# A change to a kernel

A Trainium2 kernel in Tile for eight cores. Each change is traced through the code before it is run; then its result is given, and at the end why.

## The inputs

From the reference program:

~~~python
kernel_name = 'mk_adaln_ffn_d1_seqx_r4_00b0e8'
~~~

The reference program's inputs, by name, type and shape, before any split over the cores:

~~~text
x: bfloat16 [32, 64, 1024]
cond_128: bfloat16 [32, 128]
fside_S_0: bfloat16 [64]
L0_cond_weight: bfloat16 [64, 16, 9]
L0_cond_c_weight: bfloat16 [64, 128]
L0_ffn_W: bfloat16 [1024, 1024]
L0_ffn_b: bfloat16 [1024]
L0_ffn_A: bfloat16 [4, 8, 1024]
L0_ffn_Bm: bfloat16 [4, 1024, 8]
L0_ffn_Wr: bfloat16 [4, 1024]
~~~

## The kernel

This version passes the check below.

~~~python
import numpy as np
import ml_dtypes
import concourse.bass as bass
from concourse import mybir
from concourse.libnrt import (
    PhysicalAddress,
    get_dma_mask_from_physical,
    logical_to_physical_core_id,
)
BF = mybir.dt.bfloat16
F32 = mybir.dt.float32
ACTF = mybir.ActivationFunctionType
ALU = mybir.AluOpType
AX = mybir.AxisListType
POOL = mybir.EngineType.Pool
SP = mybir.EngineType.SP
L = 1024
LB = 1032
GROUPS = [list(range(8))]
NARM = 256
CW = 256
def input_shard_spec():
    pair = ("core_a", "core_b")
    every = ("core_a", "core_b", "hbm")
    return {
        "x": (pair, None, None),
        "cond_128": (every, None),
        "L0_ffn_W": ("hbm", None),
        "L0_ffn_b": ("hbm",),
        "L0_ffn_Bm": (None, "hbm", None),
    }
def route(arm, rank):
    dst = logical_to_physical_core_id(
        arm.logical - arm.logical % 8 + rank, arm.node_id_4, trn_type="TRN2")
    pa = PhysicalAddress.from_phys(dst)
    return dict(pid=pa.pnc, routing_id=pa.rid,
                dma_engine_mask=get_dma_mask_from_physical(arm.pa.phys, dst))
def kernel(tc, ins, outs):
    nc = tc.nc
    x, cond, side = ins["x"], ins["cond_128"], ins["fside_S_0"]
    cw, ccw = ins["L0_cond_weight"], ins["L0_cond_c_weight"]
    W, b, A, Bm, Wr = (ins["L0_ffn_" + k] for k in ("W", "b", "A", "Bm", "Wr"))
    out = outs[0]
    consts = np.zeros((128, 164), dtype=np.float32)
    consts[:, :128] = np.eye(128)
    for p in range(64):
        consts[p, 128 + p // 16] = 1.0
        consts[p, 132 + p % 32] = 1.0
    ctab = nc.inline_tensor(consts.astype(ml_dtypes.bfloat16), name="ctab")
    with tc.tile_pool(name="sb", bufs=1) as sb, \
            tc.tile_pool(name="ps", bufs=1, space=bass.MemoryType.PSUM) as ps:
        cst = sb.tile([128, 164], BF, name="cst")
        wn = sb.tile([64, 144], BF, name="wn")
        xs = [sb.tile([128, 2, LB], BF, name=f"xs{t}") for t in range(2)]
        xr = [sb.tile([128, 2, 512], BF, name=f"xr{s}") for s in range(2)]
        sm = sb.tile([128, 128], BF, name="sm")
        srow = sb.tile([1, 64], BF, name="srow")
        ga_n = sb.tile([36, L], BF, name="ga_n")
        b_n = sb.tile([128, 4, 4, 8], BF, name="b_n")
        bt = sb.tile([33, 512], BF, name="bt")
        wnat = [sb.tile([128, 2, L], BF, name=f"wnat{i}") for i in range(2)]
        wz = sb.tile([128, 512], BF, name="wz")
        nc.vector.memset(wz[:], 0.0)
        for t in range(2):
            nc.vector.memset(xs[t][:, :, 0:4], 0.0)
            nc.vector.memset(xs[t][:, :, 1027:1032], 0.0)
        nc.scalar.preload_act_table(ACTF.Exp)
        nc.scalar.dma_start(out=wn[:], in_=cw.rearrange("o c k -> o (c k)"))
        nc.scalar.dma_start(out=cst[:], in_=ctab[:, :])
        for arm in tc.SwitchCoreId([POOL, SP], n=NARM):
            h = arm.logical % 2
            def load_x(eng, t, gp, s):
                q = gp * 64 + s * 32
                n0 = 4 * h + 2 * t
                eng.dma_start(
                    out=xs[t][q:q + 32, :, 4 - s:1028 - s],
                    in_=x[n0:n0 + 2, gp * 32:gp * 32 + 32, :].rearrange("n c l -> c n l"))
            def load_w(i):
                nc.sync.dma_start(
                    out=wnat[i][:],
                    in_=W[i * 256:(i + 1) * 256, :].rearrange("(a p) l -> p a l", p=128))
            load_x(nc.sync, 0, 0, 0)
            load_x(nc.gpsimd, 0, 1, 0)
            load_x(nc.sync, 0, 0, 1)
            load_x(nc.gpsimd, 0, 1, 1)
            load_w(0)
            load_x(nc.sync, 1, 0, 0)
            load_x(nc.gpsimd, 1, 1, 0)
            load_x(nc.sync, 1, 0, 1)
            load_x(nc.gpsimd, 1, 1, 1)
            load_w(1)
            for s in range(2):
                g = h ^ s
                nc.sync.dma_start(
                    out=xr[s][:],
                    in_=x[4 * g:4 * g + 4, :, h * 512:(h + 1) * 512]
                    .rearrange("(t n) c l -> (n c) t l", t=2))
        nc.gpsimd.dma_start(out=sm[0:64, :], in_=ccw[:, :])
        nc.gpsimd.dma_start(out=sm[64:68, :], in_=cond[:, :])
        nc.gpsimd.dma_start(out=srow[:], in_=side.rearrange("(a c) -> a c", a=1))
        nc.gpsimd.dma_start(out=ga_n[0:32, :], in_=A.rearrange("e r i -> (e r) i"))
        nc.gpsimd.dma_start(out=ga_n[32:36, :], in_=Wr[:, :])
        nc.gpsimd.dma_start(out=b_n[:], in_=Bm.rearrange("e (p j) r -> p e j r", j=4))
        nc.gpsimd.dma_start(out=bt[32:33, :], in_=b.rearrange("(a c) -> a c", a=1))
        ident = cst[:, 0:128]
        pwarm = ps.tile([128, 512], F32, name="pwarm", tag="po", bufs=2)
        for i in range(7):
            nc.tensor.matmul(pwarm[:], wz[:, 0:128], wz[:], start=True, stop=True)
        wexp = sb.tile([64, 2, 11, 32], BF, name="wexp")
        mk32 = sb.tile([64, 4], F32, name="mk32")
        nc.vector.memset(wexp[:, :, 0], 0.0)
        nc.vector.memset(wexp[:, :, 10], 0.0)
        nc.vector.tensor_copy(mk32[:], cst[0:64, 128:132])
        wv = wn[:].rearrange("o (c k) -> o k c", k=9)
        for g in range(4):
            dst = wexp[:, g // 2, 1:10, (g % 2) * 16:(g % 2) * 16 + 16]
            if g % 2 == 0:
                nc.vector.tensor_scalar(
                    out=dst, in0=wv, scalar1=mk32[:, g:g + 1], scalar2=None, op0=ALU.mult)
            else:
                nc.scalar.activation(dst, wv, ACTF.Copy, scale=mk32[:, g:g + 1])
        pw = ps.tile([128, 10, 32], F32, name="pw", tag="pt", bufs=2)
        for gp in range(2):
            for d in range(10):
                nc.tensor.matmul(
                    pw[gp * 64:gp * 64 + 64, d, :],
                    wexp[:, gp, d:d + 2, :].rearrange("o s c -> o (s c)"),
                    cst[0:64, 132:164], start=True, stop=True)
        t2 = sb.tile([128, 6, 4, 32], BF, name="t2")
        for r in range(4):
            m0 = r // 2
            d0 = 1 - r % 2
            src = pw[:, d0:d0 + 9:2, :]
            if r % 2 == 0:
                nc.vector.tensor_copy(t2[:, m0:m0 + 5, r, :], src)
            else:
                nc.scalar.copy(t2[:, m0:m0 + 5, r, :], src)
        smT = sb.tile([128, 68], BF, name="smT")
        pm = ps.tile([128, 68], BF, name="pm", tag="pt", bufs=2)
        nc.tensor.transpose(pm[:], sm[0:68, :], cst[0:68, 0:68])
        nc.vector.tensor_copy(smT[:], pm[:])
        condb = sb.tile([128, 4, 128], BF, name="condb")
        nc.vector.tensor_copy(
            condb[:], smT[:, 64:68].unsqueeze(2).to_broadcast([128, 4, 128]))
        ones = sb.tile([1, 128], BF, name="ones")
        nc.vector.memset(ones[:], 1.0)
        pb = ps.tile([128, 4, 64], F32, name="pb", tag="pt", bufs=2)
        for n in range(4):
            nc.tensor.matmul(pb[:, n, :], condb[:, n, :], smT[:, 0:64], start=True, stop=False)
            nc.tensor.matmul(pb[:, n, :], ones[:], srow[:], start=False, stop=True)
        beta = sb.tile([128, 4, 2, 32], F32, name="beta")
        nc.vector.tensor_copy(beta[:].rearrange("p n g c -> p n (g c)"), pb[:])
        yT = [sb.tile([128, 8, 2, 2, 32], BF, name=f"yT{t}") for t in range(2)]
        yS = [sb.tile([128, 8, 128], BF, name=f"yS{t}") for t in range(2)]
        prT = [sb.tile([33, 128], BF, name=f"prT{t}") for t in range(2)]
        prS = [sb.tile([33, 128], BF, name=f"prS{t}") for t in range(2)]
        for t in range(2):
            nc.vector.memset(prT[t][32:33], 1.0)
            nc.vector.memset(prS[t][32:33], 1.0)
        gaT = sb.tile([128, 8, 36], BF, name="gaT")
        WT = sb.tile([128, 8, 4, 128], BF, name="WT")
        NCH = 512 // CW
        recv = [sb.tile([128, 8, CW], BF, name=f"rv{k}") for k in range(4 * NCH)]
        def conv(t):
            for hh in range(2):
                pc = [ps.tile([128, 4, 2, 32], F32, name=f"pc{gp}", tag=f"pc{gp}", bufs=2)
                      for gp in range(2)]
                for n in range(2):
                    for m in (1, 2, 3, 4, 0, 5):
                        for gp in range(2):
                            r0, r1 = (0, 2) if m == 0 else (2, 4) if m == 5 else (0, 4)
                            o = 512 * hh + 2 * m
                            nc.tensor.matmul(
                                pc[gp][:, r0:r1, n, :],
                                xs[t][gp * 64:gp * 64 + 64, n, o:o + 509:4],
                                t2[gp * 64:gp * 64 + 64, m, r0:r1, :],
                                start=(m == 1), stop=(m == 5), skip_group_check=True)
                for gp in range(2):
                    nc.vector.tensor_tensor(
                        out=yT[t][:, 4 * hh:4 * hh + 4, :, gp, :], in0=pc[gp][:],
                        in1=beta[:, 2 * t:2 * t + 2, gp, :].unsqueeze(1)
                        .to_broadcast([128, 4, 2, 32]),
                        op=ALU.add)
        def pos(kt):
            o = 512 * (kt // 4) + kt % 4
            return slice(o, o + 509, 4)
        def wtrans(ot):
            pt = ps.tile([128, 8, 128], BF, name="ptw", tag="pt", bufs=2)
            for kt in range(8):
                nc.tensor.transpose(pt[:, kt, :], wnat[ot // 2][:, ot % 2, pos(kt)], ident)
            nc.scalar.copy(WT[:, :, ot, :], pt[:])
        def lora_weights():
            pg = ps.tile([128, 8, 36], BF, name="pg", tag="pt", bufs=2)
            for kt in range(8):
                nc.tensor.transpose(pg[:, kt, :], ga_n[:, pos(kt)], cst[0:36, 0:36])
            nc.vector.tensor_copy(gaT[:], pg[:])
            b_p = sb.tile([128, 4, 4, 8], BF, name="b_p")
            nc.gpsimd.tensor_copy(b_p[:], b_n[:].rearrange("p e j r -> p j e r"))
            pbt = ps.tile([32, 4, 128], BF, name="pbt", tag="pt", bufs=2)
            for j in range(4):
                nc.tensor.transpose(
                    pbt[:, j, :], b_p[:, j].rearrange("p e r -> p (e r)"), ident)
            nc.scalar.copy(bt[0:32, :].rearrange("k (p j) -> k j p", j=4), pbt[:])
        def ycol(t, kt):
            return yT[t][:, kt].rearrange("p n g c -> p (n g c)")
        def gates(t):
            pg = ps.tile([128, 36], F32, name="pgt", tag="pt", bufs=2)
            for kt in range(8):
                nc.tensor.matmul(pg[:], ycol(t, kt), gaT[:, kt, :], start=(kt == 0), stop=(kt == 7))
            gs = sb.tile([128, 36], F32, name=f"gs{t}")
            nc.vector.tensor_copy(gs[:], pg[:])
            nmx = sb.tile([128, 1], F32, name=f"nmx{t}")
            nc.vector.tensor_reduce(out=nmx[:], in_=gs[:, 32:36], axis=AX.X, op=ALU.max, negate=True)
            ex = sb.tile([128, 4], F32, name=f"ex{t}")
            sme = sb.tile([128, 1], F32, name=f"sme{t}")
            nc.scalar.activation(ex[:], gs[:, 32:36], ACTF.Exp, bias=nmx[:], accum_out=sme[:])
            rs = sb.tile([128, 1], F32, name=f"rs{t}")
            nc.vector.reciprocal(rs[:], sme[:])
            gt = sb.tile([128, 4], F32, name=f"gt{t}")
            nc.vector.tensor_scalar(
                out=gt[:], in0=ex[:], scalar1=rs[:], scalar2=2.0, op0=ALU.mult, op1=ALU.mult)
            pr = sb.tile([128, 4, 8], BF, name=f"pr{t}")
            nc.vector.tensor_tensor(
                out=pr[:], in0=gs[:, 0:32].rearrange("p (e r) -> p e r", e=4),
                in1=gt[:].unsqueeze(2).to_broadcast([128, 4, 8]), op=ALU.mult)
            ppt = ps.tile([32, 128], BF, name="ppt", tag="pt", bufs=2)
            nc.tensor.transpose(ppt[:], pr[:].rearrange("p e r -> p (e r)"), ident)
            nc.vector.tensor_copy(prT[t][0:32], ppt[:])
        def ffn(k):
            tl, c = divmod(k, NCH)
            t, s = tl // 2, tl % 2
            po = ps.tile([128, CW], F32, name="po", tag="po", bufs=2)
            q = CW // 128
            for kt in range(8):
                nc.tensor.matmul(
                    po[:], yS[t][:, kt, :] if s else ycol(t, kt),
                    WT[:, kt, c * q:(c + 1) * q, :].rearrange("p a c -> p (a c)"),
                    start=(kt == 0), stop=False)
            nc.tensor.matmul(
                po[:], (prS if s else prT)[t][:], bt[:, c * CW:(c + 1) * CW],
                start=False, stop=True)
            nc.vector.tensor_tensor(
                out=recv[k][:, 0, :], in0=po[:], in1=xr[s][:, t, c * CW:(c + 1) * CW], op=ALU.add)
        ov = out.rearrange("(p g t n) c l -> (n c) p g t l", g=2, t=2, n=2)
        with tc.collective(
            replica_groups=GROUPS, sems=4 + 4 * NCH,
            shared_outs=[t_[:] for t_ in (*yS, *prS, *recv)],
        ) as cc:
            def swap(t):
                for arm in tc.SwitchCoreId([POOL], n=NARM):
                    to = route(arm, arm.logical % 8 ^ 1)
                    cc.remote_dma(
                        yS[t][:], yT[t][:].rearrange("p k n g c -> p k (n g c)"),
                        remote_sem=cc.sems[2 * t], **to)
                    cc.remote_dma(
                        prS[t][0:32], prT[t][0:32], remote_sem=cc.sems[2 * t + 1], **to)
                cc.wait_inc(cc.sems[2 * t], 16, acquire=[yS[t][:]])
                cc.wait_inc(cc.sems[2 * t + 1], 16, acquire=[prS[t][:]])
            def gather(ks):
                for arm in tc.SwitchCoreId([POOL, SP], n=NARM):
                    rank = arm.logical % 8
                    if rank == 0:
                        cc.wait_entry_barrier(synchronizes=[])
                    for k in ks:
                        tl, c = divmod(k, NCH)
                        t, s = tl // 2, tl % 2
                        sem = cc.sems[4 + k]
                        if rank == 0:
                            cc.wait_inc(sem, 80, acquire=[recv[k][:]])
                            for h in range(2):
                                o = h * 512 + c * CW
                                nc.sync.dma_start(
                                    out=ov[:, :, h ^ s, t, o:o + CW],
                                    in_=recv[k][:, h:8:2, :])
                        else:
                            cc.remote_dma(
                                recv[k][:, rank, :], recv[k][:, 0, :], remote_sem=sem,
                                **route(arm, 0))
            conv(0)
            wtrans(0)
            wtrans(1)
            lora_weights()
            gates(0)
            swap(0)
            own0 = list(range(NCH))
            ffn(0)
            wtrans(2)
            wtrans(3)
            ffn(1)
            gather(own0)
            conv(1)
            gates(1)
            swap(1)
            rest = list(range(NCH, 4 * NCH))
            for k in rest:
                ffn(k)
            gather(rest)
~~~

## The check

Each version is built for the chip and then run in the instruction-level simulator with its race detector on. The run must end, and the outputs must be finite and agree with the reference within bounds. A version can fail by a data race, a semaphore race, a deadlock, NaN or inf, wrong values, a read of memory that it has not written, or a refusal by the build. The simulator fills memory that was never written with NaN and refuses most reads of bytes that still belong to an earlier tile. Tile gives a tile its slot at its first write; tiles of one tag take their slots in the order in which the code first writes them, while other ready work may be reordered; a deadlock over slots is found when the kernel is built.

## Change 1, to the kernel above

~~~diff
--- before.py
+++ after.py
@@ -36,6 +36,9 @@
     return dict(pid=pa.pnc, routing_id=pa.rid,
                 dma_engine_mask=get_dma_mask_from_physical(arm.pa.phys, dst))
 def kernel(tc, ins, outs):
+    with tc.manual_schedule():
+        build(tc, ins, outs)
+def build(tc, ins, outs):
     nc = tc.nc
     x, cond, side = ins["x"], ins["cond_128"], ins["fside_S_0"]
     cw, ccw = ins["L0_cond_weight"], ins["L0_cond_c_weight"]
@@ -53,63 +56,72 @@
         wn = sb.tile([64, 144], BF, name="wn")
         xs = [sb.tile([128, 2, LB], BF, name=f"xs{t}") for t in range(2)]
         xr = [sb.tile([128, 2, 512], BF, name=f"xr{s}") for s in range(2)]
-        sm = sb.tile([128, 128], BF, name="sm")
-        srow = sb.tile([1, 64], BF, name="srow")
+        sm = sb.tile([64, 128], BF, name="sm")
+        cnd = sb.tile([4, 128], BF, name="cnd")
+        srow = sb.tile([128, 64], BF, name="srow")
+        ones = sb.tile([128, 128], BF, name="ones")
         ga_n = sb.tile([36, L], BF, name="ga_n")
         b_n = sb.tile([128, 4, 4, 8], BF, name="b_n")
-        bt = sb.tile([33, 512], BF, name="bt")
-        wnat = [sb.tile([128, 2, L], BF, name=f"wnat{i}") for i in range(2)]
-        wz = sb.tile([128, 512], BF, name="wz")
+        bt = sb.tile([128, 512], BF, name="bt")
+        wnat = [sb.tile([128, L], BF, name=f"wnat{i}") for i in range(4)]
+        wz = sb.tile([128, 256], BF, name="wz")
+        wexp = sb.tile([64, 2, 11, 32], BF, name="wexp")
+        mk32 = sb.tile([64, 4], F32, name="mk32")
+        prp = [sb.tile([128, 128], BF, name=f"prp{i}") for i in range(4)]
+        nc.scalar.dma_start(out=wn[:], in_=cw.rearrange("o c k -> o (c k)"))
+        nc.scalar.preload_act_table(ACTF.Exp)
+        nc.gpsimd.dma_start(out=cst[:], in_=ctab[:, :])
+        nc.gpsimd.dma_start(out=sm[:], in_=ccw[:, :])
+        nc.gpsimd.dma_start(out=cnd[:], in_=cond[:, :])
         nc.vector.memset(wz[:], 0.0)
         for t in range(2):
             nc.vector.memset(xs[t][:, :, 0:4], 0.0)
-            nc.vector.memset(xs[t][:, :, 1027:1032], 0.0)
-        nc.scalar.preload_act_table(ACTF.Exp)
-        nc.scalar.dma_start(out=wn[:], in_=cw.rearrange("o c k -> o (c k)"))
-        nc.scalar.dma_start(out=cst[:], in_=ctab[:, :])
+            nc.vector.memset(xs[t][:, :, 1027:LB], 0.0)
+        nc.vector.memset(srow[:], 0.0)
+        nc.vector.memset(ones[:], 1.0)
+        nc.gpsimd.dma_start(out=srow[0:1, :], in_=side.rearrange("(a c) -> a c", a=1))
+        nc.gpsimd.dma_start(out=ga_n[0:32, :], in_=A.rearrange("e r i -> (e r) i"))
+        nc.gpsimd.dma_start(out=ga_n[32:36, :], in_=Wr[:, :])
+        nc.vector.memset(wexp[:, :, 0], 0.0)
+        nc.vector.memset(wexp[:, :, 10], 0.0)
+        nc.vector.memset(bt[:], 0.0)
+        for i in range(4):
+            nc.vector.memset(prp[i][:, 32:128], 0.0)
+            nc.vector.memset(prp[i][:, 32:33], 1.0)
         for arm in tc.SwitchCoreId([POOL, SP], n=NARM):
             h = arm.logical % 2
-            def load_x(eng, t, gp, s):
-                q = gp * 64 + s * 32
-                n0 = 4 * h + 2 * t
+            def load_x(eng, t, n, gp):
+                src = x[4 * h + 2 * t + n, gp * 32:gp * 32 + 32, :]
                 eng.dma_start(
-                    out=xs[t][q:q + 32, :, 4 - s:1028 - s],
-                    in_=x[n0:n0 + 2, gp * 32:gp * 32 + 32, :].rearrange("n c l -> c n l"))
+                    out=xs[t][gp * 64:gp * 64 + 64, n, 4:1027],
+                    in_=bass.AP(tensor=src.tensor, offset=src.offset,
+                                ap=[[1, 2], [L, 32], [1, L - 1]]))
             def load_w(i):
-                nc.sync.dma_start(
-                    out=wnat[i][:],
-                    in_=W[i * 256:(i + 1) * 256, :].rearrange("(a p) l -> p a l", p=128))
-            load_x(nc.sync, 0, 0, 0)
-            load_x(nc.gpsimd, 0, 1, 0)
-            load_x(nc.sync, 0, 0, 1)
-            load_x(nc.gpsimd, 0, 1, 1)
-            load_w(0)
-            load_x(nc.sync, 1, 0, 0)
-            load_x(nc.gpsimd, 1, 1, 0)
-            load_x(nc.sync, 1, 0, 1)
-            load_x(nc.gpsimd, 1, 1, 1)
-            load_w(1)
-            for s in range(2):
+                nc.sync.dma_start(out=wnat[i][:], in_=W[i * 128:(i + 1) * 128, :])
+            def load_r(s):
                 g = h ^ s
                 nc.sync.dma_start(
                     out=xr[s][:],
                     in_=x[4 * g:4 * g + 4, :, h * 512:(h + 1) * 512]
                     .rearrange("(t n) c l -> (n c) t l", t=2))
-        nc.gpsimd.dma_start(out=sm[0:64, :], in_=ccw[:, :])
-        nc.gpsimd.dma_start(out=sm[64:68, :], in_=cond[:, :])
-        nc.gpsimd.dma_start(out=srow[:], in_=side.rearrange("(a c) -> a c", a=1))
-        nc.gpsimd.dma_start(out=ga_n[0:32, :], in_=A.rearrange("e r i -> (e r) i"))
-        nc.gpsimd.dma_start(out=ga_n[32:36, :], in_=Wr[:, :])
+            for n in range(2):
+                for gp in range(2):
+                    load_x(nc.sync, 0, n, gp)
+                    load_x(nc.gpsimd, 1, n, gp)
+            load_w(0)
+            load_w(1)
+            load_r(0)
+            load_r(1)
+            load_w(2)
+            load_w(3)
         nc.gpsimd.dma_start(out=b_n[:], in_=Bm.rearrange("e (p j) r -> p e j r", j=4))
         nc.gpsimd.dma_start(out=bt[32:33, :], in_=b.rearrange("(a c) -> a c", a=1))
         ident = cst[:, 0:128]
-        pwarm = ps.tile([128, 512], F32, name="pwarm", tag="po", bufs=2)
-        for i in range(7):
-            nc.tensor.matmul(pwarm[:], wz[:, 0:128], wz[:], start=True, stop=True)
-        wexp = sb.tile([64, 2, 11, 32], BF, name="wexp")
-        mk32 = sb.tile([64, 4], F32, name="mk32")
-        nc.vector.memset(wexp[:, :, 0], 0.0)
-        nc.vector.memset(wexp[:, :, 10], 0.0)
+        def warm(n):
+            pwarm = ps.tile([128, 256], F32, name="pwarm", tag="po", bufs=3)
+            for i in range(n):
+                nc.tensor.matmul(pwarm[:], wz[:, 0:128], wz[:], start=True, stop=True)
+        warm(12)
         nc.vector.tensor_copy(mk32[:], cst[0:64, 128:132])
         wv = wn[:].rearrange("o (c k) -> o k c", k=9)
         for g in range(4):
@@ -137,161 +149,174 @@
                 nc.scalar.copy(t2[:, m0:m0 + 5, r, :], src)
         smT = sb.tile([128, 68], BF, name="smT")
         pm = ps.tile([128, 68], BF, name="pm", tag="pt", bufs=2)
-        nc.tensor.transpose(pm[:], sm[0:68, :], cst[0:68, 0:68])
-        nc.vector.tensor_copy(smT[:], pm[:])
+        nc.tensor.transpose(pm[:, 64:68], cnd[:], cst[0:4, 0:4])
+        nc.tensor.transpose(pm[:, 0:64], sm[:], cst[0:64, 0:64])
         condb = sb.tile([128, 4, 128], BF, name="condb")
-        nc.vector.tensor_copy(
-            condb[:], smT[:, 64:68].unsqueeze(2).to_broadcast([128, 4, 128]))
-        ones = sb.tile([1, 128], BF, name="ones")
-        nc.vector.memset(ones[:], 1.0)
-        pb = ps.tile([128, 4, 64], F32, name="pb", tag="pt", bufs=2)
-        for n in range(4):
-            nc.tensor.matmul(pb[:, n, :], condb[:, n, :], smT[:, 0:64], start=True, stop=False)
-            nc.tensor.matmul(pb[:, n, :], ones[:], srow[:], start=False, stop=True)
+        nc.scalar.copy(condb[:], pm[:, 64:68].unsqueeze(2).to_broadcast([128, 4, 128]))
+        nc.vector.tensor_copy(smT[:, 0:64], pm[:, 0:64])
+        def bias():
+            pb = ps.tile([128, 4, 64], F32, name="pb", tag="pt", bufs=2)
+            for n in range(4):
+                nc.tensor.matmul(pb[:, n, :], condb[:, n, :], smT[:, 0:64], start=True, stop=False)
+                nc.tensor.matmul(pb[:, n, :], ones[:], srow[:], start=False, stop=True)
+            nc.vector.tensor_copy(beta[:].rearrange("p n g c -> p n (g c)"), pb[:])
         beta = sb.tile([128, 4, 2, 32], F32, name="beta")
-        nc.vector.tensor_copy(beta[:].rearrange("p n g c -> p n (g c)"), pb[:])
         yT = [sb.tile([128, 8, 2, 2, 32], BF, name=f"yT{t}") for t in range(2)]
         yS = [sb.tile([128, 8, 128], BF, name=f"yS{t}") for t in range(2)]
-        prT = [sb.tile([33, 128], BF, name=f"prT{t}") for t in range(2)]
-        prS = [sb.tile([33, 128], BF, name=f"prS{t}") for t in range(2)]
-        for t in range(2):
-            nc.vector.memset(prT[t][32:33], 1.0)
-            nc.vector.memset(prS[t][32:33], 1.0)
+        prT = [sb.tile([128, 128], BF, name=f"prT{i}") for i in range(4)]
         gaT = sb.tile([128, 8, 36], BF, name="gaT")
         WT = sb.tile([128, 8, 4, 128], BF, name="WT")
-        NCH = 512 // CW
-        recv = [sb.tile([128, 8, CW], BF, name=f"rv{k}") for k in range(4 * NCH)]
-        def conv(t):
-            for hh in range(2):
-                pc = [ps.tile([128, 4, 2, 32], F32, name=f"pc{gp}", tag=f"pc{gp}", bufs=2)
-                      for gp in range(2)]
-                for n in range(2):
-                    for m in (1, 2, 3, 4, 0, 5):
-                        for gp in range(2):
-                            r0, r1 = (0, 2) if m == 0 else (2, 4) if m == 5 else (0, 4)
-                            o = 512 * hh + 2 * m
-                            nc.tensor.matmul(
-                                pc[gp][:, r0:r1, n, :],
-                                xs[t][gp * 64:gp * 64 + 64, n, o:o + 509:4],
-                                t2[gp * 64:gp * 64 + 64, m, r0:r1, :],
-                                start=(m == 1), stop=(m == 5), skip_group_check=True)
-                for gp in range(2):
-                    nc.vector.tensor_tensor(
-                        out=yT[t][:, 4 * hh:4 * hh + 4, :, gp, :], in0=pc[gp][:],
-                        in1=beta[:, 2 * t:2 * t + 2, gp, :].unsqueeze(1)
-                        .to_broadcast([128, 4, 2, 32]),
-                        op=ALU.add)
+        recv = [sb.tile([128, 8, CW], BF, name=f"rv{k}") for k in range(8)]
+        pcs = {}
+        def conv_half(t, hh):
+            if hh == 0:
+                pcs[t] = [ps.tile([128, 2, 4, 2, 32], F32, name=f"pc{gp}", tag=f"pc{gp}", bufs=1)
+                          for gp in range(2)]
+            pc = [p_[:, hh] for p_ in pcs[t]]
+            for n in range(2):
+                for m in (1, 2, 3, 4, 0, 5):
+                    for gp in range(2):
+                        r0, r1 = (0, 2) if m == 0 else (2, 4) if m == 5 else (0, 4)
+                        o = 512 * hh + 2 * m
+                        nc.tensor.matmul(
+                            pc[gp][:, r0:r1, n, :],
+                            xs[t][gp * 64:gp * 64 + 64, n, o:o + 509:4],
+                            t2[gp * 64:gp * 64 + 64, m, r0:r1, :],
+                            start=(m == 1), stop=(m == 5), skip_group_check=True)
+            return pc
+        def conv_evac(t, hh, pc):
+            for gp in range(2):
+                nc.vector.tensor_tensor(
+                    out=yT[t][:, 4 * hh:4 * hh + 4, :, gp, :], in0=pc[gp],
+                    in1=beta[:, 2 * t:2 * t + 2, gp, :].unsqueeze(1)
+                    .to_broadcast([128, 4, 2, 32]),
+                    op=ALU.add)
         def pos(kt):
             o = 512 * (kt // 4) + kt % 4
             return slice(o, o + 509, 4)
-        def wtrans(ot):
+        def wtrans(ot, split):
             pt = ps.tile([128, 8, 128], BF, name="ptw", tag="pt", bufs=2)
             for kt in range(8):
-                nc.tensor.transpose(pt[:, kt, :], wnat[ot // 2][:, ot % 2, pos(kt)], ident)
-            nc.scalar.copy(WT[:, :, ot, :], pt[:])
-        def lora_weights():
-            pg = ps.tile([128, 8, 36], BF, name="pg", tag="pt", bufs=2)
+                nc.tensor.transpose(pt[:, kt, :], wnat[ot][:, pos(kt)], ident)
+            nc.scalar.copy(WT[:, 0:split, ot, :], pt[:, 0:split])
+            if split < 8:
+                nc.vector.tensor_copy(WT[:, split:8, ot, :], pt[:, split:8])
+        def router_weights():
+            pg = ps.tile([128, 8, 36], BF, name="pga", tag="pt", bufs=2)
             for kt in range(8):
                 nc.tensor.transpose(pg[:, kt, :], ga_n[:, pos(kt)], cst[0:36, 0:36])
-            nc.vector.tensor_copy(gaT[:], pg[:])
+            nc.scalar.copy(gaT[:], pg[:])
+        def lora_weights():
             b_p = sb.tile([128, 4, 4, 8], BF, name="b_p")
             nc.gpsimd.tensor_copy(b_p[:], b_n[:].rearrange("p e j r -> p j e r"))
-            pbt = ps.tile([32, 4, 128], BF, name="pbt", tag="pt", bufs=2)
+            pbt = ps.tile([128, 128], BF, name="pbt", tag="pt", bufs=2)
+            nc.tensor.transpose(pbt[:], b_p[:].rearrange("p j e r -> p (j e r)"), ident)
+            btv = bt[0:32, :].rearrange("k (p j) -> k j p", j=4)
             for j in range(4):
-                nc.tensor.transpose(
-                    pbt[:, j, :], b_p[:, j].rearrange("p e r -> p (e r)"), ident)
-            nc.scalar.copy(bt[0:32, :].rearrange("k (p j) -> k j p", j=4), pbt[:])
-        def ycol(t, kt):
-            return yT[t][:, kt].rearrange("p n g c -> p (n g c)")
-        def gates(t):
-            pg = ps.tile([128, 36], F32, name="pgt", tag="pt", bufs=2)
+                nc.scalar.activation(btv[:, j], pbt[32 * j:32 * j + 32, :], ACTF.Copy, scale=2.0)
+        def ycol(tl, kt):
+            t = tl // 2
+            return yS[t][:, kt, :] if tl % 2 else yT[t][:, kt].rearrange("p n g c -> p (n g c)")
+        def gates(tl):
+            pg = ps.tile([128, 36], F32, name="pgt", tag="pg", bufs=1)
             for kt in range(8):
-                nc.tensor.matmul(pg[:], ycol(t, kt), gaT[:, kt, :], start=(kt == 0), stop=(kt == 7))
-            gs = sb.tile([128, 36], F32, name=f"gs{t}")
-            nc.vector.tensor_copy(gs[:], pg[:])
-            nmx = sb.tile([128, 1], F32, name=f"nmx{t}")
-            nc.vector.tensor_reduce(out=nmx[:], in_=gs[:, 32:36], axis=AX.X, op=ALU.max, negate=True)
-            ex = sb.tile([128, 4], F32, name=f"ex{t}")
-            sme = sb.tile([128, 1], F32, name=f"sme{t}")
-            nc.scalar.activation(ex[:], gs[:, 32:36], ACTF.Exp, bias=nmx[:], accum_out=sme[:])
-            rs = sb.tile([128, 1], F32, name=f"rs{t}")
+                nc.tensor.matmul(pg[:], ycol(tl, kt), gaT[:, kt, :], start=(kt == 0), stop=(kt == 7))
+            nmx = sb.tile([128, 1], F32, name=f"nmx{tl}")
+            nc.vector.tensor_reduce(out=nmx[:], in_=pg[:, 32:36], axis=AX.X, op=ALU.max, negate=True)
+            ex = sb.tile([128, 4], F32, name=f"ex{tl}")
+            sme = sb.tile([128, 1], F32, name=f"sme{tl}")
+            nc.scalar.activation(ex[:], pg[:, 32:36], ACTF.Exp, bias=nmx[:], accum_out=sme[:])
+            rs = sb.tile([128, 1], F32, name=f"rs{tl}")
             nc.vector.reciprocal(rs[:], sme[:])
-            gt = sb.tile([128, 4], F32, name=f"gt{t}")
-            nc.vector.tensor_scalar(
-                out=gt[:], in0=ex[:], scalar1=rs[:], scalar2=2.0, op0=ALU.mult, op1=ALU.mult)
-            pr = sb.tile([128, 4, 8], BF, name=f"pr{t}")
-            nc.vector.tensor_tensor(
-                out=pr[:], in0=gs[:, 0:32].rearrange("p (e r) -> p e r", e=4),
-                in1=gt[:].unsqueeze(2).to_broadcast([128, 4, 8]), op=ALU.mult)
-            ppt = ps.tile([32, 128], BF, name="ppt", tag="pt", bufs=2)
-            nc.tensor.transpose(ppt[:], pr[:].rearrange("p e r -> p (e r)"), ident)
-            nc.vector.tensor_copy(prT[t][0:32], ppt[:])
-        def ffn(k):
-            tl, c = divmod(k, NCH)
-            t, s = tl // 2, tl % 2
-            po = ps.tile([128, CW], F32, name="po", tag="po", bufs=2)
-            q = CW // 128
+            nc.vector.scalar_tensor_tensor(
+                out=prp[tl][:, 0:32].rearrange("p (e r) -> p e r", e=4),
+                in0=pg[:, 0:32].rearrange("p (e r) -> p e r", e=4), scalar=rs[:],
+                in1=ex[:].unsqueeze(2).to_broadcast([128, 4, 8]), op0=ALU.mult, op1=ALU.mult)
+        def ptrans(tl):
+            ppt = ps.tile([128, 128], BF, name="ppt", tag="pt", bufs=2)
+            nc.tensor.transpose(ppt[:], prp[tl][:], ident)
+            nc.vector.tensor_copy(prT[tl][:], ppt[:])
+        pos_ = {}
+        def base(k):
+            tl, c = k % 4, k // 4
+            po = pos_[k] = ps.tile([128, CW], F32, name="po", tag="po", bufs=3)
             for kt in range(8):
                 nc.tensor.matmul(
-                    po[:], yS[t][:, kt, :] if s else ycol(t, kt),
-                    WT[:, kt, c * q:(c + 1) * q, :].rearrange("p a c -> p (a c)"),
+                    po[:], ycol(tl, kt),
+                    WT[:, kt, c * 2:(c + 1) * 2, :].rearrange("p a c -> p (a c)"),
                     start=(kt == 0), stop=False)
+        def fin(k):
+            tl, c = k % 4, k // 4
+            po = pos_.pop(k)
             nc.tensor.matmul(
-                po[:], (prS if s else prT)[t][:], bt[:, c * CW:(c + 1) * CW],
-                start=False, stop=True)
+                po[:], prT[tl][:], bt[:, c * CW:(c + 1) * CW], start=False, stop=True)
             nc.vector.tensor_tensor(
-                out=recv[k][:, 0, :], in0=po[:], in1=xr[s][:, t, c * CW:(c + 1) * CW], op=ALU.add)
+                out=recv[k][:, 0, :], in0=po[:],
+                in1=xr[tl % 2][:, tl // 2, c * CW:(c + 1) * CW], op=ALU.add)
         ov = out.rearrange("(p g t n) c l -> (n c) p g t l", g=2, t=2, n=2)
         with tc.collective(
-            replica_groups=GROUPS, sems=4 + 4 * NCH,
-            shared_outs=[t_[:] for t_ in (*yS, *prS, *recv)],
+            replica_groups=GROUPS, sems=10,
+            shared_outs=[t_[:] for t_ in (*yS, *recv)],
         ) as cc:
-            def swap(t):
-                for arm in tc.SwitchCoreId([POOL], n=NARM):
-                    to = route(arm, arm.logical % 8 ^ 1)
-                    cc.remote_dma(
-                        yS[t][:], yT[t][:].rearrange("p k n g c -> p k (n g c)"),
-                        remote_sem=cc.sems[2 * t], **to)
-                    cc.remote_dma(
-                        prS[t][0:32], prT[t][0:32], remote_sem=cc.sems[2 * t + 1], **to)
-                cc.wait_inc(cc.sems[2 * t], 16, acquire=[yS[t][:]])
-                cc.wait_inc(cc.sems[2 * t + 1], 16, acquire=[prS[t][:]])
-            def gather(ks):
-                for arm in tc.SwitchCoreId([POOL, SP], n=NARM):
+            def exchange(t, ks):
+                for arm in tc.SwitchCoreId([POOL, SP] if ks else [POOL], n=NARM):
                     rank = arm.logical % 8
                     if rank == 0:
                         cc.wait_entry_barrier(synchronizes=[])
                     for k in ks:
-                        tl, c = divmod(k, NCH)
-                        t, s = tl // 2, tl % 2
-                        sem = cc.sems[4 + k]
+                        tl, c = k % 4, k // 4
+                        sem = cc.sems[2 + k]
                         if rank == 0:
                             cc.wait_inc(sem, 80, acquire=[recv[k][:]])
                             for h in range(2):
                                 o = h * 512 + c * CW
                                 nc.sync.dma_start(
-                                    out=ov[:, :, h ^ s, t, o:o + CW],
+                                    out=ov[:, :, h ^ (tl % 2), tl // 2, o:o + CW],
                                     in_=recv[k][:, h:8:2, :])
                         else:
                             cc.remote_dma(
                                 recv[k][:, rank, :], recv[k][:, 0, :], remote_sem=sem,
                                 **route(arm, 0))
-            conv(0)
-            wtrans(0)
-            wtrans(1)
+                    if t is not None:
+                        cc.remote_dma(
+                            yS[t][:], yT[t][:].rearrange("p k n g c -> p k (n g c)"),
+                            remote_sem=cc.sems[t], **route(arm, rank ^ 1))
+                if t is not None:
+                    cc.wait_inc(cc.sems[t], 16, acquire=[yS[t][:]])
+            pc = conv_half(0, 0)
+            bias()
+            conv_evac(0, 0, pc)
+            conv_evac(0, 1, conv_half(0, 1))
+            exchange(0, [])
+            router_weights()
+            wtrans(0, 5)
+            gates(0)
+            wtrans(1, 5)
             lora_weights()
-            gates(0)
-            swap(0)
-            own0 = list(range(NCH))
-            ffn(0)
-            wtrans(2)
-            wtrans(3)
-            ffn(1)
-            gather(own0)
-            conv(1)
+            base(0)
+            ptrans(0)
+            fin(0)
+            pc = conv_half(1, 0)
+            conv_evac(1, 0, pc)
+            conv_evac(1, 1, conv_half(1, 1))
+            exchange(1, [0])
             gates(1)
-            swap(1)
-            rest = list(range(NCH, 4 * NCH))
-            for k in rest:
-                ffn(k)
-            gather(rest)
+            base(1)
+            wtrans(2, 8)
+            ptrans(1)
+            fin(1)
+            gates(2)
+            base(2)
+            wtrans(3, 8)
+            ptrans(2)
+            fin(2)
+            gates(3)
+            base(3)
+            base(4)
+            fin(4)
+            ptrans(3)
+            fin(3)
+            for k in (5, 6, 7):
+                base(k)
+                fin(k)
+            exchange(None, [1, 2, 4, 3, 5, 6, 7])
~~~

### Trace

1. Hunks in order.
 - `kernel` becomes `with tc.manual_schedule()` around `build`.
 - `sm` is split into `sm` [64,128] and `cnd` [4,128]. `srow`, `ones`, `bt` and `prT` grow to 128 partitions, `wnat` becomes four tiles, `prp` is new, and several memsets move.
 - `load_x` reads through a hand-built AP of two shifted copies into columns 4:1027.
 - Warm-up uses 256 columns; tag `po` has 3 slots.
 - `pm` gets two transposes; `bias()` is deferred.
 - Conv keeps both halves in one bank per `gp`, with bufs=1. `wtrans` splits its copies, and the B transposes become one.
 - Gates read PSUM directly for four `tl`; `base`/`fin` replace `ffn`.
 - `exchange` replaces `swap`/`gather`; sems=10.

2. `load_x` values. The AP `[[1, 2], [L, 32], [1, L - 1]]` gives, for copy s, channel c, i=0..1022, x[c, i+s] at column 4+i. Copy 0 loses x[1023] at column 1027, and copy 1 loses x[0] at column 3; both now hold the memset zero. Does the conv read them? Its columns are `o:o + 509:4` with o = 512·hh+2m, so 512hh+2m+4p, always even. Columns 3 and 1027 are odd. x[0] comes from copy 0, column 4; x[1023] from copy 1, column 1026 (i=1022). The last column read is 512+10+508=1030, inside the zeroed 1027:1032. The memsets (0:4, 1027:1032) and the DMA (4:1027) cover all bytes without overlap.

3. `load_x` legality. The destination is [64,1023], the source [2,32,1023]; the counts agree (65,472), and row-major order puts s·32+c on the partition. The SBUF side steps partitions in dim 0 only, as required, and a source may repeat elements. The highest source element is 1+31·1024+1022, the last of channel 31 in the slice. Whether `dma_start` accepts unequal ranks of equal size is not printed; this stays a residual build risk.

4. PSUM space. `po` 3, `pt` 2, `pc0` 1, `pc1` 1, `pg` 1 = 8 banks. `pc` is 2·4·2·32 fp32 = 2048 B, one bank; `ptw` is 8·128·2 = 2048 B. Exactly full.

5. Conv in a shared bank. hh=0: n=0, m=1 has `start`, then m=2,3,4,0,5 accumulate; only then does n=1, m=1 clear the bank's bits, by which time n=0 is finished. hh=1 clears bits again, and the Trainium skill's PSUM page says the clear leaves data in place. Could hh=1's matmuls collide with the DVE evacuation of hh=0 in that bank? Both are accesses to one tile, and same-bank pairs of two engines in a tensor are serialized. gp=0 and gp=1 use different row tiles, but `pc0` and `pc1` are different banks. For t=1, `conv_half(1, 0)` takes the sole slot after `conv_evac(0, 1, ...)`, which precedes it.

6. `pm`. The K=4 transpose writes columns 64:68, and the K=64 one columns 0:64. Both start at row 0, so they share row group 0 rather than lying in disjoint row tiles. Counts are even and starts 4-byte aligned. ScalarE reads 64:68 and VectorE 0:64 of one bank; again serialized. `smT[:, 64:68]` is unwritten, and no line reads it now.

7. Bias. `ones` is all 1; `srow` is zeroed, then row 0 is loaded by DMA, so K=128 sums to that row. `beta` is bound before `bias()` is called, and `bias()` precedes the first evacuation.

8. LoRA padding. `prp` columns 0:32 are written by gates, column 32 is 1, 33:128 are 0, so `prT` has all 128 rows written. `bt` is zeroed first; row 32 gets b, rows 0:32 the transposed B. The single transpose puts j at partitions 32j..32j+31; `btv[:, j]` reads `pbt[32 * j:32 * j + 32, :]`, with starts 0,32,64,96 on quadrant boundaries. Factor 2.0 has moved from `gt` to this activation; doubling bf16 is exact, and row 32 is not doubled.

9. Gates. `scalar_tensor_tensor` has one PSUM tensor (`pg`), SBUF `ex` and scalar `rs`: legal. Its product is logits·rs·ex, as before without the 2. For tl=1 and 3, `ycol` reads `yS`, acquired by `wait_inc(cc.sems[t], 16, ...)` in `exchange`, traced before `gates(1)` and `gates(3)`. A and Wr have no shard entry, so local gates equal the ones formerly swapped.

10. `base`/`fin`. k=0: tl 0, c 0, WT blocks 0,1. k=4: tl 0, c 1, blocks 2,3, after `wtrans(3, 8)`. k=7: tl 3, c 1. `base(3)` and `base(4)` are open together, two of three `po` slots in separate banks, so no `start` clears the other. `fin(4)` needs only `prT[0]`. For `pt`, each tile is evacuated soon after it is filled, in the printed order; no slot cycle.

11. Semaphores. Indices 0,1 and 2..9 fit 10. Rank 0 waits for 80 from seven senders; 7·16 would be 112. Three senders on rank 0's die with 16 and four on the other with 8 give 48+32=80; `get_dma_mask_from_physical` could produce that, though its body is not printed. `route(arm, 0)` and the one send per sender and k are unchanged, so the total is unchanged too. Each semaphore is waited on once.

12. Can Pool wait in a ring? In `exchange(1, [0])` rank 0 waits for all `recv[0]` before sending `yS[1]`. Others send `recv[0]` before their own `yS[1]`, and `fin(0)` uses `yT[0]` only; their earlier `yS[0]` wait needs `exchange(0, [])`, which rank 0 has already passed. The last order `[1, 2, 4, 3, 5, 6, 7]` is the same on sender and receiver. The extra `wait_entry_barrier` for rank 0 repeats a call the earlier kernel also made more than once; it now sits in a Pool-only switch, whose handling is not shown.

13. Forecast. No certain fault emerges. The riskiest new access is the shifted two-copy load, whose missing odd columns are closed by `o:o + 509:4` with even o. What remains is builder acceptance of the unequal DMA ranks and the behaviour of `manual_schedule`. A pass is the likelier result, with a build refusal as the main alternative.

Verdict before the run: it passes the check (chance of passing: 75 in 100).

### Result

The version passed the check.

## Why change 1 passed

A near version read memory that it had not written, or went out of bounds:

~~~text
concourse.bass_interp.WorkerFailure: Worker process crashed during simulation: 1 (exit code 1), 2 (exit code 1), 3 (exit code 1), 4 (exit code 1), 5 (exit code 1), 6 (exit code 1), 7 (exit code 1), 8 (exit code 1)
Worker 1 raised ValueError: xs0_104: access pattern [[132096, 2], [1032, 64], [1, 1024]] at element offset 4, with 2-byte elements, spans bytes [8, 132088) of each partition, counted from the tensor's first byte there, but the tensor's bytes there are [0, 4128). On trn2 a run past the end does not wrap into the next partition: it lands on whatever is allocated after the tensor in the same one. Keep the access inside the tensor, or allocate one tensor that covers the whole range
[cut]
~~~

From that version to this one (the hunks that bear on the fault; 2 others are left out):

~~~diff
--- before.py
+++ after.py
@@ -76,9 +76,6 @@
         nc.vector.memset(wz[:], 0.0)
         for t in range(2):
-            nc.vector.memset(xs[t][:, :, 0:3], 0.0)
-            nc.vector.memset(xs[t][:, :, 1028:1032], 0.0)
-            for gp in range(2):
-                nc.vector.memset(xs[t][gp * 64:gp * 64 + 32, :, 3:4], 0.0)
-                nc.vector.memset(xs[t][gp * 64 + 32:gp * 64 + 64, :, 1027:1028], 0.0)
+            nc.vector.memset(xs[t][:, :, 0:4], 0.0)
+            nc.vector.memset(xs[t][:, :, 1027:LB], 0.0)
         nc.vector.memset(srow[:], 0.0)
         nc.vector.memset(ones[:], 1.0)
@@ -93,13 +89,12 @@
             nc.vector.memset(prp[i][:, 32:128], 0.0)
             nc.vector.memset(prp[i][:, 32:33], 1.0)
-        nc.gpsimd.dma_start(out=bt[32:33, :], in_=b.rearrange("(a c) -> a c", a=1))
-        for arm in tc.SwitchCoreId([SP], n=NARM):
+        for arm in tc.SwitchCoreId([POOL, SP], n=NARM):
             h = arm.logical % 2
-            def load_x(t, s):
-                n0 = 4 * h + 2 * t
-                nc.sync.dma_start(
-                    out=xs[t][:].rearrange("(g s c) n l -> g s c n l", g=2, s=2)
-                    [:, s, :, :, 4 - s:1028 - s],
-                    in_=x[n0:n0 + 2, :, :].rearrange("n (g c) l -> g c n l", g=2))
+            def load_x(eng, t, n, gp):
+                src = x[4 * h + 2 * t + n, gp * 32:gp * 32 + 32, :]
+                eng.dma_start(
+                    out=xs[t][gp * 64:gp * 64 + 64, n, 4:1027],
+                    in_=bass.AP(tensor=src.tensor, offset=src.offset,
+                                ap=[[1, 2], [L, 32], [1, L - 1]]))
             def load_w(i):
                 nc.sync.dma_start(out=wnat[i][:], in_=W[i * 128:(i + 1) * 128, :])
~~~

The easiest place to break was the SBUF side of the x load. It must put both shifted copies of 32 channels on 64 partitions, and a view that blocks partitions would split them over two dims. The line that keeps it right is `out=xs[t][gp * 64:gp * 64 + 64, n, 4:1027]`: partitions come from dim 0 alone, with one run of 1023 elements after it. At n=1 the run ends at element 1032+1026=2058, byte 4118 of the 4128 in a partition. The shift by s sits in the DRAM source, `ap=[[1, 2], [L, 32], [1, L - 1]]`.

The near version's `xs[t][:].rearrange("(g s c) n l -> g s c n l", g=2, s=2)` put g in dim 0 (step 132096, 64 rows of 2064) and left c and n to merge into `[1032, 64]`. Within a partition that is 8+2·(63·1032+1024)=132088 bytes, the figure in the message.

The rule comes from the message and from the Trainium skill's DMA page, which agree: later dims step inside the partition's row.

The two memsets, 0:4 and `1027:LB`, cover the columns that the shorter run no longer writes, so no column is left unwritten.

On a chip. No chip run of this version is shown, and a pass in the simulator leaves that open.

The trace in hindsight. The forecast was right. Step 3 decided it ("steps partitions in dim 0 only"); step 2's column counts hold on recount.

Step 12 is false in "rank 0 waits for all `recv[0]` before sending `yS[1]`": `cc.wait_inc` executes nothing by default and holds no engine. Later accesses to the buffers in `acquire=` wait, here the `nc.sync.dma_start` reads of `recv[k]` and the matmul reads of `yS[t]`, none of them on Pool, so the step's "earlier `yS[0]` wait" does not hold Pool either. Its "`fin(0)` uses `yT[0]` only" is also false: `base(0)` reads `yT[0]`, while `fin(0)` reads `prT[0]`, `bt`, `xr[0]` and the PSUM tile. Step 10's "`fin(4)` needs only `prT[0]`" likewise omits `bt` and `xr[0]`. Step 9's "logits·rs·ex" misnames the first factor: `pg[:, 0:32]` holds the products with A, while the router logits are `pg[:, 32:36]`, from which `ex` is made.

Step 11's 48+32 split is a guess about an unprinted body; step 9 assumes that unlisted inputs are replicated. The pass settles the unequal DMA ranks, `manual_schedule` and the Pool-only barrier call.

To carry over. When a DMA load into SBUF is merged over several partition blocks, write out the SBUF-side pattern and check that only dim 0 steps partitions and that each run ends within the tensor's bytes in one partition. When the run is shortened to fit, check that memsets cover the columns it drops and that no read needs data there.
